# A change to a kernel

A Trainium2 kernel in Tile for eight cores. Each change is traced through the code before it is run; then its result is given, and at the end why.

## The inputs

From the reference program:

~~~python
kernel_name = 'mk_adj_ffn_d2_adj_r2_a02c66'
~~~

The reference program's inputs, by name, type and shape, before any split over the cores:

~~~text
x: bfloat16 [128, 64, 128]
adj: bfloat16 [128, 64, 64]
L0_gnn_W: bfloat16 [128, 128]
L0_gnn_a: bfloat16 [256, 1]
L0_ffn_Wr: bfloat16 [128, 8]
L0_ffn_W1s: bfloat16 [128, 512]
L0_ffn_b1s: bfloat16 [512]
L0_ffn_W2s: bfloat16 [512, 128]
L0_ffn_b2s: bfloat16 [128]
L0_ffn_W1p: bfloat16 [8, 128, 512]
L0_ffn_b1p: bfloat16 [8, 512]
L0_ffn_W2p: bfloat16 [8, 512, 128]
L0_ffn_b2p: bfloat16 [8, 128]
L1_gnn_W_t: bfloat16 [128, 128]
L1_gnn_b_t: bfloat16 [128]
L1_gnn_W_h: bfloat16 [128, 128]
L1_gnn_theta: bfloat16 [128, 128]
L1_ffn_Wg: bfloat16 [128, 8]
L1_ffn_bg: bfloat16 [8]
L1_ffn_W1: bfloat16 [8, 128, 256]
L1_ffn_b1: bfloat16 [8, 256]
L1_ffn_W2: bfloat16 [8, 256, 128]
L1_ffn_b2: bfloat16 [8, 128]
~~~

## The kernel

This version passes the check below.

~~~python
from contextlib import ExitStack
from concourse import mybir
from concourse.masks import make_identity
BF = mybir.dt.bfloat16
F32 = mybir.dt.float32
ACT = mybir.ActivationFunctionType
ALU = mybir.AluOpType
AX = mybir.AxisListType
D = 128
GR = [(0, 2), (2, 3), (5, 3)]
TIE = 2.0 ** -20
def input_shard_spec():
    ax = ("core_a", "core_b", "hbm")
    return {"x": (ax, None, None), "adj": (ax, None, None)}
def kernel(tc, ins, outs):
    nc = tc.nc
    out = outs[0]
    with ExitStack() as es:
        cp = es.enter_context(tc.sbuf_pool(name="const", bufs=1))
        hp = es.enter_context(tc.sbuf_pool(name="hid", bufs=3))
        pu = es.enter_context(tc.psum_pool(name="pu", bufs=2))
        pd = es.enter_context(tc.psum_pool(name="pd", bufs=2))
        pm = es.enter_context(tc.psum_pool(name="pm", bufs=2))
        def cst(shape, dt, name):
            return cp.tile(shape, dt, name=name)
        def pmt(shape, dt):
            return pm.tile(shape, dt, name="mm")
        x_v = ins["x"].rearrange("(k b) t d -> (b t) k d", b=2)
        adj_v = ins["adj"].rearrange("(k b) i j -> (b i) k j", b=2)
        x_sb = cst([128, 8, D], BF, "x")
        adj_sb = cst([128, 8, 64], BF, "adj")
        W_sb = cst([128, D], BF, "W0")
        a_sb = cst([128, 2], BF, "a0")
        Wr_sb = cst([128, 8], BF, "Wr")
        b1raw = cst([52, 128], BF, "b1raw")
        b2cat = cst([9, D], BF, "b2cat")
        W1 = cst([128, 9, 512], BF, "W1")
        W2 = cst([128, 9, 4, D], BF, "W2")
        G3 = cst([128, 3, D], BF, "G3")
        bt = cst([1, D], BF, "bt")
        Wg_sb = cst([128, 8], BF, "Wg")
        bg = cst([1, 8], BF, "bg")
        b2r = cst([8, D], BF, "b2r")
        V1 = cst([128, 8, 256], BF, "V1")
        V2 = cst([128, 8, 2, D], BF, "V2")
        def ldx(g):
            k0, n = GR[g]
            nc.sync.dma_start(x_sb[:, k0:k0 + n, :], x_v[:, k0:k0 + n, :])
        ldx(0)
        nc.scalar.dma_start(adj_sb[:], adj_v)
        nc.sync.dma_start(W_sb[:], ins["L0_gnn_W"][:, :])
        nc.sync.dma_start(a_sb[:], ins["L0_gnn_a"].rearrange("(c f) o -> f (c o)", c=2))
        ldx(1)
        ldx(2)
        nc.sync.dma_start(b1raw[0:4, :], ins["L0_ffn_b1s"].rearrange("(c f) -> c f", c=4))
        nc.sync.dma_start(b1raw[4:36, :], ins["L0_ffn_b1p"].rearrange("e (c f) -> (e c) f", c=4))
        nc.sync.dma_start(b1raw[36:52, :], ins["L1_ffn_b1"].rearrange("e (c f) -> (e c) f", c=2))
        nc.sync.dma_start(Wr_sb[:], ins["L0_ffn_Wr"][:, :])
        nc.sync.dma_start(W1[:, 0, :], ins["L0_ffn_W1s"][:, :])
        nc.sync.dma_start(W2[:, 0, :, :], ins["L0_ffn_W2s"].rearrange("(c f) d -> f c d", c=4))
        nc.sync.dma_start(b2cat[0:8, :], ins["L0_ffn_b2p"][:, :])
        nc.sync.dma_start(b2cat[8:9, :], ins["L0_ffn_b2s"].rearrange("(o d) -> o d", o=1))
        for e in range(8):
            nc.sync.dma_start(W1[:, 1 + e, :], ins["L0_ffn_W1p"][e, :, :])
            nc.sync.dma_start(W2[:, 1 + e, :, :], ins["L0_ffn_W2p"][e, :, :].rearrange("(c f) d -> f c d", c=4))
        nc.sync.dma_start(G3[:, 0, :], ins["L1_gnn_theta"][:, :])
        nc.sync.dma_start(G3[:, 1, :], ins["L1_gnn_W_t"][:, :])
        nc.sync.dma_start(G3[:, 2, :], ins["L1_gnn_W_h"][:, :])
        nc.sync.dma_start(bt[:], ins["L1_gnn_b_t"].rearrange("(o d) -> o d", o=1))
        nc.sync.dma_start(Wg_sb[:], ins["L1_ffn_Wg"][:, :])
        nc.sync.dma_start(bg[:], ins["L1_ffn_bg"].rearrange("(o d) -> o d", o=1))
        nc.sync.dma_start(b2r[:], ins["L1_ffn_b2"][:, :])
        nc.sync.dma_start(V1[:], ins["L1_ffn_W1"].rearrange("e d f -> d e f"))
        nc.sync.dma_start(V2[:], ins["L1_ffn_W2"].rearrange("e (c f) d -> f e c d", c=2))
        nc.scalar.preload_act_table_set("natural_log_exp_and_others")
        ident = cst([128, 128], BF, "ident")
        make_identity(nc, ident[:])
        eps6 = cst([128, 1], F32, "eps6")
        nc.vector.memset(eps6[:], 1e-6)
        eps5 = cst([128, 1], F32, "eps5")
        nc.vector.memset(eps5[:], 1e-5)
        mhalf = cst([128, 8], F32, "mhalf")
        nc.vector.memset(mhalf[:], -0.5)
        ones1 = cst([1, 128], BF, "ones1")
        nc.vector.memset(ones1[:], 1.0)
        P_bd = cst([128, 8, 128], BF, "Pbd")
        nc.gpsimd.memset(P_bd[:], 0.0)
        A_bd = cst([128, 8, 128], BF, "Abd")
        nc.gpsimd.memset(A_bd[:], 0.0)
        tie = cst([128, 8], F32, "tie")
        nc.gpsimd.iota(tie[:], pattern=[[1, 8]], base=0, channel_multiplier=0, allow_small_or_imprecise_dtypes=True)
        nc.gpsimd.tensor_scalar(tie[:], tie[:], -TIE, None, op0=ALU.mult)
        mT = [cst([9, 8, 128], BF, f"mT{i}") for i in range(2)]
        nc.gpsimd.memset(mT[0][:], 1.0)
        WT_ps = pmt([128, 128], BF)
        nc.tensor.transpose(WT_ps[:], W_sb[:], ident[:])
        WT = cst([128, 128], BF, "WT")
        nc.vector.tensor_copy(WT[:], WT_ps[:])
        wa_ps = pmt([128, 2], F32)
        nc.tensor.matmul(wa_ps[:], lhsT=WT[:], rhs=a_sb[:], start=True, stop=True)
        wa = cst([128, 2, 64], BF, "wa")
        nc.vector.tensor_copy(wa[:], wa_ps[:].unsqueeze(2).to_broadcast([128, 2, 64]))
        ladj = cst([128, 8, 64], F32, "ladj")
        xn = {}
        xT = {}
        for i in "abcd":
            xn[i] = cst([128, 8, D], BF, f"xn{i}")
            xT[i] = cst([128, 8, 128], BF, f"xT{i}")
        stt = cst([128, 4, 8, 6], F32, "stats")
        mvt = cst([128, 4, 8, 2], F32, "mv")
        rst = cst([128, 4, 8], F32, "rstd")
        x1 = cst([128, 8, D], F32, "x1")
        x2 = cst([128, 8, D], F32, "x2")
        x2m = cst([128, 8, D], F32, "x2m")
        x3 = cst([128, 8, D], F32, "x3")
        x4 = cst([128, 8, D], F32, "x4")
        yo = cst([128, 8, D], BF, "yo")
        def layernorm(g, src, l, fast=False):
            k0, n = GR[g]
            s = slice(k0, k0 + n)
            li = "abcd".index(l)
            for k in range(k0, k0 + n):
                nc.vector.bn_stats(stt[:, li, k, :], src[:, k, :])
            for k in range(k0, k0 + n):
                nc.vector.bn_aggr(mvt[:, li, k, :], stt[:, li, k, :])
            rs = rst[:, li, s]
            if fast:
                nc.scalar.activation(rs, mvt[:, li, s, 1], ACT.Ln, bias=eps5[:])
                nc.scalar.activation(rs, rs, ACT.Exp, scale=-0.5)
            else:
                nc.vector.tensor_scalar(rs, mvt[:, li, s, 1], 1e-5, None, op0=ALU.add)
                nc.gpsimd.tensor_tensor(rs, rs, mhalf[:, 0:n], op=ALU.pow)
            for k in range(k0, k0 + n):
                eng = nc.vector if (fast and k % 2 == 0) else nc.gpsimd
                eng.tensor_scalar(xn[l][:, k, :], src[:, k, :], mvt[:, li, k, 0:1], rst[:, li, k:k + 1],
                                  op0=ALU.subtract, op1=ALU.mult)
            ps = pmt([128, n, 128], BF)
            for k in range(n):
                nc.tensor.transpose(ps[:, k, :], xn[l][:, k0 + k, :], ident[:])
            nc.vector.tensor_copy(xT[l][:, s, :], ps[:])
        e_t = cst([128, 8, 64], F32, "e")
        rl = cst([128, 8, 64], F32, "rl")
        mx = cst([128, 8], F32, "mx")
        sm = cst([128, 8], F32, "sm")
        wh = cst([128, 8, D], BF, "wh")
        pt = cst([128, 8, 128], BF, "pt")
        def gnn0(g):
            k0, n = GR[g]
            s = slice(k0, k0 + n)
            nc.scalar.activation(ladj[:, s, :], adj_sb[:, s, :], ACT.Ln, bias=eps6[:], scale=1.0)
            layernorm(g, x_sb, "a", fast=True)
            xt = xT["a"]
            z = pmt([128, n, 64], F32)
            nc.tensor.matmul(z[0:64, :, :], lhsT=wa[:, 1, :], rhs=xt[:, s, 0:64], start=True, stop=False, skip_group_check=True)
            nc.tensor.matmul(z[64:128, :, :], lhsT=wa[:, 1, :], rhs=xt[:, s, 64:128], start=True, stop=False, skip_group_check=True)
            for k in range(n):
                nc.tensor.matmul(z[:, k, :], lhsT=xt[:, k0 + k, :], rhs=wa[:, 0, :], start=False, stop=(k == n - 1), skip_group_check=True)
            wh_ps = pd.tile([128, n, D], F32, name="dn")
            for k in range(n):
                nc.tensor.matmul(wh_ps[:, k, :], lhsT=xt[:, k0 + k, :], rhs=W_sb[:], start=True, stop=True)
            e = e_t[:, s, :]
            nc.scalar.activation(rl[:, s, :], z[:], ACT.Relu, scale=0.8)
            nc.vector.scalar_tensor_tensor(e, z[:], 0.2, ladj[:, s, :], op0=ALU.mult, op1=ALU.add)
            nc.vector.tensor_tensor(e, e, rl[:, s, :], op=ALU.add)
            nc.vector.tensor_reduce(mx[:, s], e, axis=AX.X, op=ALU.max)
            nc.vector.tensor_tensor(e, e, mx[:, s].unsqueeze(2).to_broadcast([128, n, 64]), op=ALU.subtract)
            for b in range(2):
                q = slice(64 * b, 64 * b + 64)
                nc.scalar.activation(P_bd[q, s, q], e_t[q, s, :], ACT.Exp)
            nc.scalar.copy(wh[:, s, :], wh_ps[:])
            pt_ps = pmt([128, n, 128], BF)
            for k in range(n):
                nc.tensor.transpose(pt_ps[:, k, :], P_bd[:, k0 + k, :], ident[:])
            nc.vector.tensor_copy(pt[:, s, :], pt_ps[:])
            nc.vector.tensor_reduce(sm[:, s], P_bd[:, s, :], axis=AX.X, op=ALU.add)
            nc.vector.reciprocal(sm[:, s], sm[:, s])
            o_ps = pu.tile([128, n, D], F32, name="up")
            for k in range(n):
                nc.tensor.matmul(o_ps[:, k, :], lhsT=pt[:, k0 + k, :], rhs=wh[:, k0 + k, :], start=True, stop=True)
            for k in range(n):
                nc.vector.scalar_tensor_tensor(x1[:, k0 + k, :], o_ps[:, k, :], sm[:, k0 + k:k0 + k + 1], x_sb[:, k0 + k, :], op0=ALU.mult, op1=ALU.add)
        AT = cst([128, 8, 128], BF, "AT")
        def adjnorm():
            nrm = cst([128, 8], F32, "nrm")
            nc.vector.tensor_reduce(nrm[:], adj_sb[:], axis=AX.X, op=ALU.add)
            nc.vector.tensor_scalar(nrm[:], nrm[:], 1e-6, None, op0=ALU.add)
            nc.gpsimd.tensor_tensor(nrm[:], nrm[:], mhalf[:], op=ALU.pow)
            for k in range(8):
                for b in range(2):
                    q = slice(b * 64, b * 64 + 64)
                    nc.gpsimd.tensor_scalar(A_bd[q, k, q], adj_sb[q, k, :], nrm[q, k:k + 1], None, op0=ALU.mult)
            for h in range(2):
                ps = pmt([128, 4, 128], BF)
                for k in range(4):
                    nc.tensor.transpose(ps[:, k, :], A_bd[:, h * 4 + k, :], ident[:])
                nc.vector.tensor_tensor(AT[:, h * 4:h * 4 + 4, :], ps[:],
                                        nrm[:, h * 4:h * 4 + 4].unsqueeze(2).to_broadcast([128, 4, 128]), op=ALU.mult)
        lg = [cst([128, 8, 8], F32, f"lg{i}") for i in range(2)]
        m8 = [cst([128, 8, 8], F32, f"m8{i}") for i in range(2)]
        mk = [cst([128, 8, 8], F32, f"mk{i}") for i in range(2)]
        mkb = [cst([128, 8, 8], BF, f"mkb{i}") for i in range(2)]
        cc_t = cst([128, 8], F32, "cc")
        dd_t = cst([128, 8, 8], F32, "dd")
        def router(g, i, xt, Wsb, bias):
            k0, n = GR[g]
            s = slice(k0, k0 + n)
            ps = pmt([128, n, 8], F32)
            for k in range(n):
                nc.tensor.matmul(ps[:, k, :], lhsT=xt[:, k0 + k, :], rhs=Wsb[:], start=True, stop=True)
            l = lg[i][:, s, :]
            nc.vector.tensor_tensor(l, ps[:], bias[:].unsqueeze(1).to_broadcast([128, n, 8]), op=ALU.add)
            for k in range(k0, k0 + n):
                nc.vector.max(m8[i][:, k, :], lg[i][:, k, :])
            m = mk[i][:, s, :]
            m2 = m8[i][:, s, 1:2].to_broadcast([128, n, 8])
            nc.vector.tensor_tensor(m, l, m2, op=ALU.is_ge)
            if i == 0:
                nc.vector.tensor_tensor(cc_t[:, s], m8[i][:, s, 0], m8[i][:, s, 1], op=ALU.add)
                d = dd_t[:, s, :]
                nc.vector.scalar_tensor_tensor(d, cc_t[:, s].unsqueeze(2).to_broadcast([128, n, 8]), -0.5, l, op0=ALU.mult, op1=ALU.add)
                nc.scalar.activation(d, d, ACT.Tanh)
                nc.vector.tensor_scalar(d, d, 0.5, 0.5, op0=ALU.mult, op1=ALU.add)
                nc.vector.tensor_tensor(m, m, d, op=ALU.mult)
            nc.gpsimd.tensor_copy(mkb[i][:, s, :], m)
            t_ps = pmt([8, n, 128], BF)
            for k in range(n):
                nc.tensor.transpose(t_ps[:, k, :], mkb[i][:, k0 + k, :], ident[:])
            nc.vector.tensor_copy(mT[i][0:8, s, :], t_ps[:])
        def expert(gs, xt, w1, w2, b1col, nch, extra=None):
            k0 = GR[gs[0]][0]
            n = sum(GR[g][1] for g in gs)
            T = n * 128
            hT = hp.tile([128, nch, 640], BF, name=f"hT{nch}")
            xf = xt[:, k0:k0 + n, :].rearrange("p k t -> p (k t)")
            for c in range(nch):
                up = pu.tile([128, 640], F32, name="up")
                for t0 in range(0, T, 512):
                    t1 = min(T, t0 + 512)
                    nc.tensor.matmul(up[:, t0:t1], lhsT=w1[:, c * 128:(c + 1) * 128], rhs=xf[:, t0:t1], start=True, stop=True)
                nc.scalar.activation(hT[:, c, 0:T], up[:, 0:T], ACT.Gelu, bias=b1T[:, b1col + c:b1col + c + 1], scale=1.0)
            res = []
            for g in gs:
                g0, gn = GR[g]
                dn = pd.tile([128, gn, D], F32, name="dn")
                for k in range(gn):
                    kk = g0 - k0 + k
                    for c in range(nch):
                        nc.tensor.matmul(dn[:, k, :], lhsT=hT[:, c, kk * 128:(kk + 1) * 128], rhs=w2[:, c, :],
                                         start=(c == 0), stop=(c == nch - 1 and extra is None))
                    if extra is not None:
                        nc.tensor.matmul(dn[:, k, :], lhsT=extra[0][:, g0 + k, :], rhs=extra[1][:], start=False, stop=True)
                res.append((g, dn))
            return res
        def l0_step(gs, e):
            if e < 0:
                for g, dn in expert(gs, xT["b"], W1[:, 0, :], W2[:, 0, :, :], 0, 4, extra=(mT[0], b2cat)):
                    k0, n = GR[g]
                    nc.vector.tensor_tensor(x2[:, k0:k0 + n, :], dn[:], x1[:, k0:k0 + n, :], op=ALU.add)
                return
            for g, dn in expert(gs, xT["b"], W1[:, 1 + e, :], W2[:, 1 + e, :, :], 4 + 4 * e, 4):
                k0, n = GR[g]
                for k in range(n):
                    kk = k0 + k
                    nc.vector.scalar_tensor_tensor(x2[:, kk, :], dn[:, k, :], mk[0][:, kk, e:e + 1], x2[:, kk, :], op0=ALU.mult, op1=ALU.add)
        def l1_step(gs, e):
            for g, dn in expert(gs, xT["d"], V1[:, e, :], V2[:, e, :, :], 36 + 2 * e, 2):
                k0, n = GR[g]
                for k in range(n):
                    kk = k0 + k
                    dst = yo if e == 7 else x4
                    nc.vector.scalar_tensor_tensor(dst[:, kk, :], dn[:, k, :], mk[1][:, kk, e:e + 1], x4[:, kk, :], op0=ALU.mult, op1=ALU.add)
        f_t = cst([128, 8, D], BF, "f")
        th_t = cst([128, 8, D], F32, "th")
        o_t = cst([128, 8, D], F32, "o")
        mn_t = cst([128, 8, D], F32, "mn")
        pre_t = cst([128, 8, D], F32, "pre")
        def gnn1(g):
            k0, n = GR[g]
            s = slice(k0, k0 + n)
            nc.gpsimd.tensor_scalar(x2m[:, s, :], x2[:, s, :], -2.0, None, op0=ALU.add)
            layernorm(g, x2, "c")
            xt = xT["c"]
            f_ps = pmt([128, n, D], F32)
            for k in range(n):
                nc.tensor.matmul(f_ps[:, k, :], lhsT=xt[:, k0 + k, :], rhs=G3[:, 0, :], start=True, stop=True)
            nc.vector.tensor_copy(f_t[:, s, :], f_ps[:])
            t_ps = pmt([128, n, D], F32)
            for k in range(n):
                nc.tensor.matmul(t_ps[:, k, :], lhsT=xt[:, k0 + k, :], rhs=G3[:, 1, :], start=True, stop=False)
                nc.tensor.matmul(t_ps[:, k, :], lhsT=ones1[:], rhs=bt[:], start=False, stop=True)
            th = th_t[:, s, :]
            nc.scalar.activation(th, t_ps[:], ACT.Tanh, scale=0.5)
            d_ps = pmt([128, n, D], F32)
            for k in range(n):
                nc.tensor.matmul(d_ps[:, k, :], lhsT=AT[:, k0 + k, :], rhs=f_t[:, k0 + k, :], start=True, stop=False)
                nc.tensor.matmul(d_ps[:, k, :], lhsT=xt[:, k0 + k, :], rhs=nWh[:], start=False, stop=True)
            h_ps = pmt([128, n, D], F32)
            for k in range(n):
                nc.tensor.matmul(h_ps[:, k, :], lhsT=xt[:, k0 + k, :], rhs=G3[:, 2, :], start=True, stop=True)
            o = o_t[:, s, :]
            mn = mn_t[:, s, :]
            nc.vector.scalar_tensor_tensor(th, th, 1.0, d_ps[:], op0=ALU.add, op1=ALU.mult)
            nc.vector.scalar_tensor_tensor(o, th, 0.5, h_ps[:], op0=ALU.mult, op1=ALU.add)
            nc.vector.tensor_scalar(mn, o, 0.0, 0.5, op0=ALU.min, op1=ALU.mult)
            nc.scalar.activation(mn, mn, ACT.Tanh, scale=-1.0)
            nc.vector.scalar_tensor_tensor(pre_t[:, s, :], o, 0.0, x2m[:, s, :], op0=ALU.max, op1=ALU.add)
            nc.vector.tensor_scalar(mn, mn, 1.0, None, op0=ALU.add)
            nc.vector.reciprocal(mn, mn)
            nc.vector.scalar_tensor_tensor(x3[:, s, :], mn, 2.0, pre_t[:, s, :], op0=ALU.mult, op1=ALU.add)
        def pre1(g):
            k0, n = GR[g]
            s = slice(k0, k0 + n)
            layernorm(g, x3, "d")
            router(g, 1, xT["d"], Wg_sb, bgt)
            y_ps = pmt([128, n, D], F32)
            for k in range(n):
                nc.tensor.matmul(y_ps[:, k, :], lhsT=mT[1][0:8, k0 + k, :], rhs=b2r[:], start=True, stop=True)
            nc.vector.tensor_tensor(x4[:, s, :], y_ps[:], x3[:, s, :], op=ALU.add)
        out_v = out.rearrange("(r k b) t d -> (b t) r k d", r=8, b=2)
        def exchange(i, k0, n):
            every = cst([128, 8, n, D], BF, f"every{i}")
            ev = every[:].rearrange("p r k d -> p r (k d)")
            with tc.collective(replica_groups=[list(range(8))], shared_outs=[ev], sems=1) as cc:
                (recv,) = cc.sems
                inc = cc.remote_dma_broadcast_einops(ev, yo[:, k0:k0 + n, :].rearrange("p k d -> p (k d)"), remote_sem=recv, repeat="R p f -> S p R f")
                cc.wait_inc(recv, inc, acquire=[ev])
            for r in range(8):
                nc.sync.dma_start(out_v[:, r, k0:k0 + n, :], every[:, r, :, :])
        gnn0(0)
        layernorm(0, x1, "b")
        gnn0(1)
        b1T_ps = pmt([128, 52], BF)
        nc.tensor.transpose(b1T_ps[:], b1raw[:], ident[0:52, 0:52])
        b1T = cst([128, 52], F32, "b1T")
        nc.vector.tensor_copy(b1T[:], b1T_ps[:])
        gnn0(2)
        router(0, 0, xT["b"], Wr_sb, tie)
        l0_step([0], -1)
        layernorm(1, x1, "b")
        router(1, 0, xT["b"], Wr_sb, tie)
        l0_step([0], 0)
        l0_step([1], -1)
        l0_step([1], 0)
        layernorm(2, x1, "b")
        router(2, 0, xT["b"], Wr_sb, tie)
        nWh = cst([128, D], BF, "nWh")
        nc.gpsimd.tensor_scalar(nWh[:], G3[:, 2, :], -1.0, None, op0=ALU.mult)
        bg_ps = pmt([128, 8], F32)
        nc.tensor.matmul(bg_ps[:], lhsT=ones1[:], rhs=bg[:], start=True, stop=True)
        bgt = cst([128, 8], F32, "bgt")
        nc.vector.tensor_tensor(bgt[:], bg_ps[:], tie[:], op=ALU.add)
        adjnorm()
        for e in range(1, 8):
            l0_step([0, 1], e)
        gnn1(0)
        gnn1(1)
        pre1(0)
        pre1(1)
        for e in range(-1, 8):
            l0_step([2], e)
        gnn1(2)
        pre1(2)
        for e in range(8):
            l1_step([0, 1], e)
        exchange(0, 0, 5)
        for e in range(8):
            l1_step([2], e)
        exchange(1, 5, 3)
~~~

## The check

Each version is built for the chip and then run in the instruction-level simulator with its race detector on. The run must end, and the outputs must be finite and agree with the reference within bounds. A version can fail by a data race, a semaphore race, a deadlock, NaN or inf, wrong values, a read of memory that it has not written, or a refusal by the build. The simulator fills memory that was never written with NaN and refuses most reads of bytes that still belong to an earlier tile. Tile gives a tile its slot at its first write; tiles of one tag take their slots in the order in which the code first writes them, while other ready work may be reordered; a deadlock over slots is found when the kernel is built.

## Change 1, to the kernel above

~~~diff
--- before.py
+++ after.py
@@ -6,29 +6,62 @@
 ACT = mybir.ActivationFunctionType
 ALU = mybir.AluOpType
 AX = mybir.AxisListType
+ENG = mybir.EngineType
 D = 128
-GR = [(0, 2), (2, 3), (5, 3)]
+GR = [(0, 2), (2, 4), (6, 2)]
 TIE = 2.0 ** -20
 def input_shard_spec():
     ax = ("core_a", "core_b", "hbm")
     return {"x": (ax, None, None), "adj": (ax, None, None)}
+class Weaver:
+    def __init__(self):
+        self.flags = {}
+        self.now = 0.0
+    def set(self, flag, lat=0.0):
+        self.flags[flag] = self.now + lat
+    def run(self, streams):
+        st = [[t, i, g, None] for i, (t, g) in enumerate(streams)]
+        while st:
+            ready = []
+            for s in st:
+                if s[3] is None:
+                    ready.append((s[0], s[1], s))
+                elif s[3] in self.flags:
+                    ready.append((max(s[0], self.flags[s[3]]), s[1], s))
+            assert ready, [s[3] for s in st]
+            t, _, s = min(ready, key=lambda r: r[:2])
+            self.now = max(self.now, t)
+            s[3] = None
+            try:
+                y = next(s[2])
+            except StopIteration:
+                st.remove(s)
+                continue
+            if isinstance(y, str):
+                s[0], s[3] = t, y
+            else:
+                s[0] = t + y
 def kernel(tc, ins, outs):
     nc = tc.nc
     out = outs[0]
     with ExitStack() as es:
         cp = es.enter_context(tc.sbuf_pool(name="const", bufs=1))
         hp = es.enter_context(tc.sbuf_pool(name="hid", bufs=3))
+        tp = es.enter_context(tc.sbuf_pool(name="tmp", bufs=3))
         pu = es.enter_context(tc.psum_pool(name="pu", bufs=2))
         pd = es.enter_context(tc.psum_pool(name="pd", bufs=2))
         pm = es.enter_context(tc.psum_pool(name="pm", bufs=2))
+        es.enter_context(tc.manual_schedule(engines={ENG.PE, ENG.Activation, ENG.DVE, ENG.Pool, ENG.SP}))
         def cst(shape, dt, name):
             return cp.tile(shape, dt, name=name)
         def pmt(shape, dt):
             return pm.tile(shape, dt, name="mm")
         x_v = ins["x"].rearrange("(k b) t d -> (b t) k d", b=2)
         adj_v = ins["adj"].rearrange("(k b) i j -> (b i) k j", b=2)
+        adj_b = ins["adj"].rearrange("(k b) i j -> b i k j", b=2)
         x_sb = cst([128, 8, D], BF, "x")
         adj_sb = cst([128, 8, 64], BF, "adj")
+        A_bd = cst([128, 8, 128], BF, "Abd")
         W_sb = cst([128, D], BF, "W0")
         a_sb = cst([128, 2], BF, "a0")
         Wr_sb = cst([128, 8], BF, "Wr")
@@ -43,35 +76,41 @@
         b2r = cst([8, D], BF, "b2r")
         V1 = cst([128, 8, 256], BF, "V1")
         V2 = cst([128, 8, 2, D], BF, "V2")
-        def ldx(g):
-            k0, n = GR[g]
-            nc.sync.dma_start(x_sb[:, k0:k0 + n, :], x_v[:, k0:k0 + n, :])
-        ldx(0)
-        nc.scalar.dma_start(adj_sb[:], adj_v)
-        nc.sync.dma_start(W_sb[:], ins["L0_gnn_W"][:, :])
-        nc.sync.dma_start(a_sb[:], ins["L0_gnn_a"].rearrange("(c f) o -> f (c o)", c=2))
-        ldx(1)
-        ldx(2)
-        nc.sync.dma_start(b1raw[0:4, :], ins["L0_ffn_b1s"].rearrange("(c f) -> c f", c=4))
-        nc.sync.dma_start(b1raw[4:36, :], ins["L0_ffn_b1p"].rearrange("e (c f) -> (e c) f", c=4))
+        def ldx(eng, g):
+            k0, n = GR[g]
+            eng.dma_start(x_sb[:, k0:k0 + n, :], x_v[:, k0:k0 + n, :])
+        def lda(eng, g):
+            k0, n = GR[g]
+            eng.dma_start(adj_sb[:, k0:k0 + n, :], adj_v[:, k0:k0 + n, :])
+        ldx(nc.sync, 0)
+        nc.scalar.dma_start(W_sb[:], ins["L0_gnn_W"][:, :])
+        lda(nc.sync, 0)
+        nc.scalar.dma_start(a_sb[:], ins["L0_gnn_a"].rearrange("(c f) o -> f (c o)", c=2))
+        ldx(nc.sync, 1)
+        lda(nc.sync, 1)
+        nc.sync.dma_start(Wr_sb[:], ins["L0_ffn_Wr"][:, :])
+        nc.sync.dma_start(b1raw[0:32, :], ins["L0_ffn_b1p"].rearrange("e (c f) -> (e c) f", c=4))
+        nc.sync.dma_start(b1raw[32:36, :], ins["L0_ffn_b1s"].rearrange("(c f) -> c f", c=4))
         nc.sync.dma_start(b1raw[36:52, :], ins["L1_ffn_b1"].rearrange("e (c f) -> (e c) f", c=2))
-        nc.sync.dma_start(Wr_sb[:], ins["L0_ffn_Wr"][:, :])
-        nc.sync.dma_start(W1[:, 0, :], ins["L0_ffn_W1s"][:, :])
-        nc.sync.dma_start(W2[:, 0, :, :], ins["L0_ffn_W2s"].rearrange("(c f) d -> f c d", c=4))
+        def lde(e):
+            w1 = ins["L0_ffn_W1s"][:, :] if e == 8 else ins["L0_ffn_W1p"][e, :, :]
+            w2 = ins["L0_ffn_W2s"] if e == 8 else ins["L0_ffn_W2p"][e, :, :]
+            nc.sync.dma_start(W1[:, e, :], w1)
+            nc.sync.dma_start(W2[:, e, :, :], w2.rearrange("(c f) d -> f c d", c=4))
+        lde(0)
+        lde(1)
+        ldx(nc.sync, 2)
+        lda(nc.sync, 2)
+        for e in range(2, 9):
+            lde(e)
         nc.sync.dma_start(b2cat[0:8, :], ins["L0_ffn_b2p"][:, :])
         nc.sync.dma_start(b2cat[8:9, :], ins["L0_ffn_b2s"].rearrange("(o d) -> o d", o=1))
-        for e in range(8):
-            nc.sync.dma_start(W1[:, 1 + e, :], ins["L0_ffn_W1p"][e, :, :])
-            nc.sync.dma_start(W2[:, 1 + e, :, :], ins["L0_ffn_W2p"][e, :, :].rearrange("(c f) d -> f c d", c=4))
-        nc.sync.dma_start(G3[:, 0, :], ins["L1_gnn_theta"][:, :])
-        nc.sync.dma_start(G3[:, 1, :], ins["L1_gnn_W_t"][:, :])
-        nc.sync.dma_start(G3[:, 2, :], ins["L1_gnn_W_h"][:, :])
+        for i, nm in enumerate(["theta", "W_t", "W_h"]):
+            nc.sync.dma_start(G3[:, i, :], ins["L1_gnn_" + nm][:, :])
         nc.sync.dma_start(bt[:], ins["L1_gnn_b_t"].rearrange("(o d) -> o d", o=1))
         nc.sync.dma_start(Wg_sb[:], ins["L1_ffn_Wg"][:, :])
         nc.sync.dma_start(bg[:], ins["L1_ffn_bg"].rearrange("(o d) -> o d", o=1))
         nc.sync.dma_start(b2r[:], ins["L1_ffn_b2"][:, :])
-        nc.sync.dma_start(V1[:], ins["L1_ffn_W1"].rearrange("e d f -> d e f"))
-        nc.sync.dma_start(V2[:], ins["L1_ffn_W2"].rearrange("e (c f) d -> f e c d", c=2))
         nc.scalar.preload_act_table_set("natural_log_exp_and_others")
         ident = cst([128, 128], BF, "ident")
         make_identity(nc, ident[:])
@@ -79,27 +118,24 @@
         nc.vector.memset(eps6[:], 1e-6)
         eps5 = cst([128, 1], F32, "eps5")
         nc.vector.memset(eps5[:], 1e-5)
-        mhalf = cst([128, 8], F32, "mhalf")
-        nc.vector.memset(mhalf[:], -0.5)
         ones1 = cst([1, 128], BF, "ones1")
         nc.vector.memset(ones1[:], 1.0)
+        onec = cst([128, 1], BF, "onec")
+        nc.vector.memset(onec[:], 1.0)
         P_bd = cst([128, 8, 128], BF, "Pbd")
-        nc.gpsimd.memset(P_bd[:], 0.0)
-        A_bd = cst([128, 8, 128], BF, "Abd")
-        nc.gpsimd.memset(A_bd[:], 0.0)
+        nc.vector.memset(P_bd[:], 0.0)
+        mhalf = cst([128, 8], F32, "mhalf")
+        nc.gpsimd.memset(mhalf[:], -0.5)
         tie = cst([128, 8], F32, "tie")
         nc.gpsimd.iota(tie[:], pattern=[[1, 8]], base=0, channel_multiplier=0, allow_small_or_imprecise_dtypes=True)
         nc.gpsimd.tensor_scalar(tie[:], tie[:], -TIE, None, op0=ALU.mult)
         mT = [cst([9, 8, 128], BF, f"mT{i}") for i in range(2)]
-        nc.gpsimd.memset(mT[0][:], 1.0)
-        WT_ps = pmt([128, 128], BF)
-        nc.tensor.transpose(WT_ps[:], W_sb[:], ident[:])
-        WT = cst([128, 128], BF, "WT")
-        nc.vector.tensor_copy(WT[:], WT_ps[:])
-        wa_ps = pmt([128, 2], F32)
-        nc.tensor.matmul(wa_ps[:], lhsT=WT[:], rhs=a_sb[:], start=True, stop=True)
+        W = Weaver()
+        b1T = cst([128, 52], F32, "b1T")
         wa = cst([128, 2, 64], BF, "wa")
-        nc.vector.tensor_copy(wa[:], wa_ps[:].unsqueeze(2).to_broadcast([128, 2, 64]))
+        nWh = cst([128, D], BF, "nWh")
+        bgt = cst([128, 8], F32, "bgt")
+        AT = cst([128, 8, 128], BF, "AT")
         ladj = cst([128, 8, 64], F32, "ladj")
         xn = {}
         xT = {}
@@ -115,86 +151,146 @@
         x3 = cst([128, 8, D], F32, "x3")
         x4 = cst([128, 8, D], F32, "x4")
         yo = cst([128, 8, D], BF, "yo")
+        def prep_wa():
+            WT_ps = pmt([128, 128], BF)
+            nc.tensor.transpose(WT_ps[:], W_sb[:], ident[:])
+            WT = cst([128, 128], BF, "WT")
+            nc.vector.tensor_copy(WT[:], WT_ps[:])
+            wa_ps = pmt([128, 2], F32)
+            nc.tensor.matmul(wa_ps[:], lhsT=WT[:], rhs=a_sb[:], start=True, stop=True)
+            nc.vector.tensor_copy(wa[:], wa_ps[:].unsqueeze(2).to_broadcast([128, 2, 64]))
+        def prep_b1():
+            b1T_ps = pmt([128, 52], BF)
+            nc.tensor.transpose(b1T_ps[:], b1raw[:], ident[0:52, 0:52])
+            nc.vector.tensor_copy(b1T[:], b1T_ps[:])
         def layernorm(g, src, l, fast=False):
             k0, n = GR[g]
             s = slice(k0, k0 + n)
             li = "abcd".index(l)
             for k in range(k0, k0 + n):
                 nc.vector.bn_stats(stt[:, li, k, :], src[:, k, :])
+                yield 0.2
             for k in range(k0, k0 + n):
                 nc.vector.bn_aggr(mvt[:, li, k, :], stt[:, li, k, :])
             rs = rst[:, li, s]
             if fast:
+                yield 0.2 + 0.08 * n
                 nc.scalar.activation(rs, mvt[:, li, s, 1], ACT.Ln, bias=eps5[:])
                 nc.scalar.activation(rs, rs, ACT.Exp, scale=-0.5)
+                yield 0.6
             else:
                 nc.vector.tensor_scalar(rs, mvt[:, li, s, 1], 1e-5, None, op0=ALU.add)
                 nc.gpsimd.tensor_tensor(rs, rs, mhalf[:, 0:n], op=ALU.pow)
+                yield 0.7 + 0.25 * n
             for k in range(k0, k0 + n):
-                eng = nc.vector if (fast and k % 2 == 0) else nc.gpsimd
+                eng = nc.vector if (g == 0 and fast and k % 2 == 0) else nc.gpsimd
                 eng.tensor_scalar(xn[l][:, k, :], src[:, k, :], mvt[:, li, k, 0:1], rst[:, li, k:k + 1],
                                   op0=ALU.subtract, op1=ALU.mult)
+            yield 0.4 if (g == 0 and fast) else 0.3 + 0.24 * n
             ps = pmt([128, n, 128], BF)
             for k in range(n):
                 nc.tensor.transpose(ps[:, k, :], xn[l][:, k0 + k, :], ident[:])
             nc.vector.tensor_copy(xT[l][:, s, :], ps[:])
+            yield 0.45 + 0.14 * n
         e_t = cst([128, 8, 64], F32, "e")
-        rl = cst([128, 8, 64], F32, "rl")
         mx = cst([128, 8], F32, "mx")
         sm = cst([128, 8], F32, "sm")
         wh = cst([128, 8, D], BF, "wh")
         pt = cst([128, 8, 128], BF, "pt")
+        def bc(v, n, m):
+            return v.unsqueeze(2).to_broadcast([128, n, m])
         def gnn0(g):
             k0, n = GR[g]
             s = slice(k0, k0 + n)
-            nc.scalar.activation(ladj[:, s, :], adj_sb[:, s, :], ACT.Ln, bias=eps6[:], scale=1.0)
-            layernorm(g, x_sb, "a", fast=True)
+            if g == 0:
+                prep_wa()
+            yield from layernorm(g, x_sb, "a", fast=g < 2)
+            if g < 2:
+                nc.scalar.activation(ladj[:, s, :], adj_sb[:, s, :], ACT.Ln, bias=eps6[:], scale=1.0)
             xt = xT["a"]
             z = pmt([128, n, 64], F32)
             nc.tensor.matmul(z[0:64, :, :], lhsT=wa[:, 1, :], rhs=xt[:, s, 0:64], start=True, stop=False, skip_group_check=True)
             nc.tensor.matmul(z[64:128, :, :], lhsT=wa[:, 1, :], rhs=xt[:, s, 64:128], start=True, stop=False, skip_group_check=True)
             for k in range(n):
                 nc.tensor.matmul(z[:, k, :], lhsT=xt[:, k0 + k, :], rhs=wa[:, 0, :], start=False, stop=(k == n - 1), skip_group_check=True)
-            wh_ps = pd.tile([128, n, D], F32, name="dn")
+            wh_ps = pmt([128, n, D], F32)
             for k in range(n):
                 nc.tensor.matmul(wh_ps[:, k, :], lhsT=xt[:, k0 + k, :], rhs=W_sb[:], start=True, stop=True)
             e = e_t[:, s, :]
-            nc.scalar.activation(rl[:, s, :], z[:], ACT.Relu, scale=0.8)
-            nc.vector.scalar_tensor_tensor(e, z[:], 0.2, ladj[:, s, :], op0=ALU.mult, op1=ALU.add)
-            nc.vector.tensor_tensor(e, e, rl[:, s, :], op=ALU.add)
+            nc.vector.tensor_scalar(e, z[:], 0.2, None, op0=ALU.mult)
+            nc.vector.tensor_tensor(e, e, z[:], op=ALU.max)
+            nc.vector.tensor_tensor(e, e, ladj[:, s, :], op=ALU.add)
             nc.vector.tensor_reduce(mx[:, s], e, axis=AX.X, op=ALU.max)
-            nc.vector.tensor_tensor(e, e, mx[:, s].unsqueeze(2).to_broadcast([128, n, 64]), op=ALU.subtract)
-            for b in range(2):
-                q = slice(64 * b, 64 * b + 64)
-                nc.scalar.activation(P_bd[q, s, q], e_t[q, s, :], ACT.Exp)
-            nc.scalar.copy(wh[:, s, :], wh_ps[:])
+            nc.vector.tensor_tensor(e, e, bc(mx[:, s], n, 64), op=ALU.subtract)
+            if g == 0:
+                nc.scalar.copy(wh[:, s, :], wh_ps[:])
+            else:
+                nc.vector.tensor_copy(wh[:, s, :], wh_ps[:])
+            yield 0.5 + 0.4 * n
+            if g == 0:
+                for b in range(2):
+                    q = slice(64 * b, 64 * b + 64)
+                    nc.scalar.activation(P_bd[q, s, q], e_t[q, s, :], ACT.Exp)
+                yield 0.7
+            else:
+                nc.scalar.activation(e, e, ACT.Tanh, scale=-0.5)
+                yield 0.5
+                nc.gpsimd.tensor_scalar(e, e, 1.0, None, op0=ALU.add)
+                yield 0.6
+                nc.vector.reciprocal(e, e)
+                yield 0.5
+                for b in range(2):
+                    q = slice(64 * b, 64 * b + 64)
+                    nc.gpsimd.tensor_scalar(P_bd[q, s, q], e_t[q, s, :], 2.0, -1.0, op0=ALU.mult, op1=ALU.add)
+                yield 0.6
             pt_ps = pmt([128, n, 128], BF)
             for k in range(n):
                 nc.tensor.transpose(pt_ps[:, k, :], P_bd[:, k0 + k, :], ident[:])
             nc.vector.tensor_copy(pt[:, s, :], pt_ps[:])
-            nc.vector.tensor_reduce(sm[:, s], P_bd[:, s, :], axis=AX.X, op=ALU.add)
-            nc.vector.reciprocal(sm[:, s], sm[:, s])
-            o_ps = pu.tile([128, n, D], F32, name="up")
+            yield 0.45 + 0.14 * n
+            s_ps = pmt([128, n], F32)
+            for k in range(n):
+                nc.tensor.matmul(s_ps[:, k:k + 1], lhsT=pt[:, k0 + k, :], rhs=onec[:], start=True, stop=True)
+            o_ps = pmt([128, n, D], F32)
             for k in range(n):
                 nc.tensor.matmul(o_ps[:, k, :], lhsT=pt[:, k0 + k, :], rhs=wh[:, k0 + k, :], start=True, stop=True)
+            nc.vector.reciprocal(sm[:, s], s_ps[:])
             for k in range(n):
                 nc.vector.scalar_tensor_tensor(x1[:, k0 + k, :], o_ps[:, k, :], sm[:, k0 + k:k0 + k + 1], x_sb[:, k0 + k, :], op0=ALU.mult, op1=ALU.add)
-        AT = cst([128, 8, 128], BF, "AT")
+            yield 0.4 + 0.2 * n
+            if g == 0:
+                prep_b1()
+            yield from layernorm(g, x1, "b", fast=g == 0)
+            W.set(f"l0{g}")
+            yield from router(g, 0, xT["b"], Wr_sb, tie)
         def adjnorm():
+            yield "l00"
+            nc.gpsimd.memset(A_bd[0:64, :, 64:128], 0.0)
+            nc.gpsimd.memset(A_bd[64:128, :, 0:64], 0.0)
+            for b in range(2):
+                q = slice(b * 64, b * 64 + 64)
+                nc.sync.dma_start(A_bd[q, :, q], adj_b[b])
+            nc.gpsimd.memset(mT[0][:], 1.0)
+            nc.sync.dma_start(V1[:], ins["L1_ffn_W1"].rearrange("e d f -> d e f"))
+            nc.sync.dma_start(V2[:], ins["L1_ffn_W2"].rearrange("e (c f) d -> f e c d", c=2))
+            yield "l01"
+            yield 2.0
             nrm = cst([128, 8], F32, "nrm")
-            nc.vector.tensor_reduce(nrm[:], adj_sb[:], axis=AX.X, op=ALU.add)
+            nc.vector.tensor_reduce(nrm[:], A_bd[:], axis=AX.X, op=ALU.add)
             nc.vector.tensor_scalar(nrm[:], nrm[:], 1e-6, None, op0=ALU.add)
             nc.gpsimd.tensor_tensor(nrm[:], nrm[:], mhalf[:], op=ALU.pow)
-            for k in range(8):
-                for b in range(2):
-                    q = slice(b * 64, b * 64 + 64)
-                    nc.gpsimd.tensor_scalar(A_bd[q, k, q], adj_sb[q, k, :], nrm[q, k:k + 1], None, op0=ALU.mult)
+            nc.gpsimd.tensor_tensor(A_bd[:], A_bd[:], bc(nrm[:], 8, 128), op=ALU.mult)
+            nc.gpsimd.tensor_scalar(nWh[:], G3[:, 2, :], -1.0, None, op0=ALU.mult)
+            yield 7.0
             for h in range(2):
                 ps = pmt([128, 4, 128], BF)
                 for k in range(4):
                     nc.tensor.transpose(ps[:, k, :], A_bd[:, h * 4 + k, :], ident[:])
-                nc.vector.tensor_tensor(AT[:, h * 4:h * 4 + 4, :], ps[:],
-                                        nrm[:, h * 4:h * 4 + 4].unsqueeze(2).to_broadcast([128, 4, 128]), op=ALU.mult)
+                nc.vector.tensor_tensor(AT[:, h * 4:h * 4 + 4, :], ps[:], bc(nrm[:, h * 4:h * 4 + 4], 4, 128), op=ALU.mult)
+                yield 1.0
+            bg_ps = pmt([128, 8], F32)
+            nc.tensor.matmul(bg_ps[:], lhsT=ones1[:], rhs=bg[:], start=True, stop=True)
+            nc.vector.tensor_tensor(bgt[:], bg_ps[:], tie[:], op=ALU.add)
         lg = [cst([128, 8, 8], F32, f"lg{i}") for i in range(2)]
         m8 = [cst([128, 8, 8], F32, f"m8{i}") for i in range(2)]
         mk = [cst([128, 8, 8], F32, f"mk{i}") for i in range(2)]
@@ -209,66 +305,110 @@
                 nc.tensor.matmul(ps[:, k, :], lhsT=xt[:, k0 + k, :], rhs=Wsb[:], start=True, stop=True)
             l = lg[i][:, s, :]
             nc.vector.tensor_tensor(l, ps[:], bias[:].unsqueeze(1).to_broadcast([128, n, 8]), op=ALU.add)
+            yield 0.3
             for k in range(k0, k0 + n):
                 nc.vector.max(m8[i][:, k, :], lg[i][:, k, :])
             m = mk[i][:, s, :]
             m2 = m8[i][:, s, 1:2].to_broadcast([128, n, 8])
             nc.vector.tensor_tensor(m, l, m2, op=ALU.is_ge)
+            yield 0.2
             if i == 0:
                 nc.vector.tensor_tensor(cc_t[:, s], m8[i][:, s, 0], m8[i][:, s, 1], op=ALU.add)
                 d = dd_t[:, s, :]
-                nc.vector.scalar_tensor_tensor(d, cc_t[:, s].unsqueeze(2).to_broadcast([128, n, 8]), -0.5, l, op0=ALU.mult, op1=ALU.add)
+                nc.vector.scalar_tensor_tensor(d, bc(cc_t[:, s], n, 8), -0.5, l, op0=ALU.mult, op1=ALU.add)
+                yield 0.3
                 nc.scalar.activation(d, d, ACT.Tanh)
+                yield 0.3
                 nc.vector.tensor_scalar(d, d, 0.5, 0.5, op0=ALU.mult, op1=ALU.add)
                 nc.vector.tensor_tensor(m, m, d, op=ALU.mult)
+            W.set(f"mk{i}{g}")
             nc.gpsimd.tensor_copy(mkb[i][:, s, :], m)
+            yield 0.8
             t_ps = pmt([8, n, 128], BF)
             for k in range(n):
                 nc.tensor.transpose(t_ps[:, k, :], mkb[i][:, k0 + k, :], ident[:])
             nc.vector.tensor_copy(mT[i][0:8, s, :], t_ps[:])
-        def expert(gs, xt, w1, w2, b1col, nch, extra=None):
+            yield 0.4 + 0.14 * n
+            W.set(f"mT{i}{g}")
+        hts = {0: cst([128, 3, 4, 768], BF, "h0"), 1: cst([128, 3, 2, 768], BF, "h1")}
+        def combine(layer, g, e, dn):
+            k0, n = GR[g]
+            s = slice(k0, k0 + n)
+            if layer == 0 and e == 8:
+                nc.vector.tensor_tensor(x2[:, s, :], dn[:], x2[:, s, :], op=ALU.add)
+                W.set(f"x2{g}", 0.8)
+                return
+            if layer == 1 and e == 7:
+                for k in range(n):
+                    kk = k0 + k
+                    nc.vector.scalar_tensor_tensor(yo[:, kk, :], dn[:, k, :], mk[1][:, kk, e:e + 1], x4[:, kk, :], op0=ALU.mult, op1=ALU.add)
+                W.set(f"yo{g}", 0.8)
+                return
+            tmp = tp.tile([128, n, D], F32, name="tmp")
+            nc.vector.tensor_tensor(tmp[:], dn[:], bc(mk[layer][:, s, e], n, D), op=ALU.mult)
+            acc = x4 if layer else x2
+            src = x1 if layer == 0 and e == 0 else acc
+            nc.gpsimd.tensor_tensor(acc[:, s, :], src[:, s, :], tmp[:], op=ALU.add)
+        def downs(layer, gs, e, h, hi):
+            nch = 2 if layer else 4
+            w2 = V2[:, e, :, :] if layer else W2[:, e, :, :]
             k0 = GR[gs[0]][0]
-            n = sum(GR[g][1] for g in gs)
-            T = n * 128
-            hT = hp.tile([128, nch, 640], BF, name=f"hT{nch}")
-            xf = xt[:, k0:k0 + n, :].rearrange("p k t -> p (k t)")
-            for c in range(nch):
-                up = pu.tile([128, 640], F32, name="up")
-                for t0 in range(0, T, 512):
-                    t1 = min(T, t0 + 512)
-                    nc.tensor.matmul(up[:, t0:t1], lhsT=w1[:, c * 128:(c + 1) * 128], rhs=xf[:, t0:t1], start=True, stop=True)
-                nc.scalar.activation(hT[:, c, 0:T], up[:, 0:T], ACT.Gelu, bias=b1T[:, b1col + c:b1col + c + 1], scale=1.0)
-            res = []
             for g in gs:
                 g0, gn = GR[g]
                 dn = pd.tile([128, gn, D], F32, name="dn")
+                ex = layer == 0 and e == 8
                 for k in range(gn):
-                    kk = g0 - k0 + k
+                    t = slice((g0 - k0 + k) * 128, (g0 - k0 + k + 1) * 128)
                     for c in range(nch):
-                        nc.tensor.matmul(dn[:, k, :], lhsT=hT[:, c, kk * 128:(kk + 1) * 128], rhs=w2[:, c, :],
-                                         start=(c == 0), stop=(c == nch - 1 and extra is None))
-                    if extra is not None:
-                        nc.tensor.matmul(dn[:, k, :], lhsT=extra[0][:, g0 + k, :], rhs=extra[1][:], start=False, stop=True)
-                res.append((g, dn))
-            return res
-        def l0_step(gs, e):
-            if e < 0:
-                for g, dn in expert(gs, xT["b"], W1[:, 0, :], W2[:, 0, :, :], 0, 4, extra=(mT[0], b2cat)):
-                    k0, n = GR[g]
-                    nc.vector.tensor_tensor(x2[:, k0:k0 + n, :], dn[:], x1[:, k0:k0 + n, :], op=ALU.add)
-                return
-            for g, dn in expert(gs, xT["b"], W1[:, 1 + e, :], W2[:, 1 + e, :, :], 4 + 4 * e, 4):
-                k0, n = GR[g]
-                for k in range(n):
-                    kk = k0 + k
-                    nc.vector.scalar_tensor_tensor(x2[:, kk, :], dn[:, k, :], mk[0][:, kk, e:e + 1], x2[:, kk, :], op0=ALU.mult, op1=ALU.add)
-        def l1_step(gs, e):
-            for g, dn in expert(gs, xT["d"], V1[:, e, :], V2[:, e, :, :], 36 + 2 * e, 2):
-                k0, n = GR[g]
-                for k in range(n):
-                    kk = k0 + k
-                    dst = yo if e == 7 else x4
-                    nc.vector.scalar_tensor_tensor(dst[:, kk, :], dn[:, k, :], mk[1][:, kk, e:e + 1], x4[:, kk, :], op0=ALU.mult, op1=ALU.add)
+                        nc.tensor.matmul(dn[:, k, :], lhsT=h[:, hi, c, t], rhs=w2[:, c, :], start=(c == 0), stop=(c == nch - 1 and not ex))
+                        last = k == gn - 1 and c == nch - 1
+                        if c == nch - 1 and ex:
+                            nc.tensor.matmul(dn[:, k, :], lhsT=mT[0][:, g0 + k, :], rhs=b2cat[:], start=False, stop=True)
+                        if last:
+                            combine(layer, g, e, dn)
+                        yield
+            return
+        def main(steps):
+            pend = None
+            pn = 0
+            cnt = [0, 0]
+            for layer, gs, e, waits in steps:
+                for f in waits:
+                    if f not in W.flags and pend is not None:
+                        for _ in pend:
+                            pass
+                        pend = None
+                    yield f
+                nch = 2 if layer else 4
+                w1 = V1[:, e, :] if layer else W1[:, e, :]
+                b0 = 36 + 2 * e if layer else 4 * e
+                k0 = GR[gs[0]][0]
+                n = sum(GR[g][1] for g in gs)
+                T = n * 128
+                h = hts[layer]
+                hi = cnt[layer] % 3
+                cnt[layer] += 1
+                xf = xT["d" if layer else "b"][:, k0:k0 + n, :].rearrange("p k t -> p (k t)")
+                for c in range(nch):
+                    up = pu.tile([128, 1024], F32, name="up")
+                    for t0 in range(0, T, 512):
+                        t1 = min(T, t0 + 512)
+                        nc.tensor.matmul(up[:, t0:t1], lhsT=w1[:, c * 128:(c + 1) * 128], rhs=xf[:, t0:t1], start=True, stop=True)
+                    nc.scalar.activation(h[:, hi, c, 0:T], up[:, 0:T], ACT.Gelu, bias=b1T[:, b0 + c:b0 + c + 1], scale=1.0)
+                    if pend is not None:
+                        q = -(-pn // (nch - c)) if c < nch - 1 else pn
+                        for _ in range(q):
+                            next(pend, None)
+                        pn -= q
+                    yield 0.144 + T * 0.000833
+                if pend is not None:
+                    for _ in pend:
+                        pass
+                pend = downs(layer, gs, e, h, hi)
+                pn = n * nch
+                yield f"mk{layer}{gs[-1]}"
+            for _ in pend:
+                pass
         f_t = cst([128, 8, D], BF, "f")
         th_t = cst([128, 8, D], F32, "th")
         o_t = cst([128, 8, D], F32, "o")
@@ -277,41 +417,49 @@
         def gnn1(g):
             k0, n = GR[g]
             s = slice(k0, k0 + n)
+            yield f"x2{g}"
+            yield from layernorm(g, x2, "c")
             nc.gpsimd.tensor_scalar(x2m[:, s, :], x2[:, s, :], -2.0, None, op0=ALU.add)
-            layernorm(g, x2, "c")
             xt = xT["c"]
             f_ps = pmt([128, n, D], F32)
             for k in range(n):
                 nc.tensor.matmul(f_ps[:, k, :], lhsT=xt[:, k0 + k, :], rhs=G3[:, 0, :], start=True, stop=True)
             nc.vector.tensor_copy(f_t[:, s, :], f_ps[:])
+            yield 0.2
             t_ps = pmt([128, n, D], F32)
             for k in range(n):
                 nc.tensor.matmul(t_ps[:, k, :], lhsT=xt[:, k0 + k, :], rhs=G3[:, 1, :], start=True, stop=False)
                 nc.tensor.matmul(t_ps[:, k, :], lhsT=ones1[:], rhs=bt[:], start=False, stop=True)
             th = th_t[:, s, :]
             nc.scalar.activation(th, t_ps[:], ACT.Tanh, scale=0.5)
+            yield 0.5 + 0.2 * n
             d_ps = pmt([128, n, D], F32)
             for k in range(n):
                 nc.tensor.matmul(d_ps[:, k, :], lhsT=AT[:, k0 + k, :], rhs=f_t[:, k0 + k, :], start=True, stop=False)
                 nc.tensor.matmul(d_ps[:, k, :], lhsT=xt[:, k0 + k, :], rhs=nWh[:], start=False, stop=True)
+            th = th_t[:, s, :]
+            nc.vector.scalar_tensor_tensor(th, th, 1.0, d_ps[:], op0=ALU.add, op1=ALU.mult)
+            yield 0.3
             h_ps = pmt([128, n, D], F32)
             for k in range(n):
                 nc.tensor.matmul(h_ps[:, k, :], lhsT=xt[:, k0 + k, :], rhs=G3[:, 2, :], start=True, stop=True)
             o = o_t[:, s, :]
             mn = mn_t[:, s, :]
-            nc.vector.scalar_tensor_tensor(th, th, 1.0, d_ps[:], op0=ALU.add, op1=ALU.mult)
             nc.vector.scalar_tensor_tensor(o, th, 0.5, h_ps[:], op0=ALU.mult, op1=ALU.add)
+            yield 0.1
             nc.vector.tensor_scalar(mn, o, 0.0, 0.5, op0=ALU.min, op1=ALU.mult)
+            yield 0.3 + 0.35 * n
             nc.scalar.activation(mn, mn, ACT.Tanh, scale=-1.0)
             nc.vector.scalar_tensor_tensor(pre_t[:, s, :], o, 0.0, x2m[:, s, :], op0=ALU.max, op1=ALU.add)
+            yield 0.3 + 0.12 * n
             nc.vector.tensor_scalar(mn, mn, 1.0, None, op0=ALU.add)
             nc.vector.reciprocal(mn, mn)
+            yield 0.1
             nc.vector.scalar_tensor_tensor(x3[:, s, :], mn, 2.0, pre_t[:, s, :], op0=ALU.mult, op1=ALU.add)
-        def pre1(g):
-            k0, n = GR[g]
-            s = slice(k0, k0 + n)
-            layernorm(g, x3, "d")
-            router(g, 1, xT["d"], Wg_sb, bgt)
+            yield 0.3
+            yield from layernorm(g, x3, "d")
+            W.set(f"l1{g}")
+            yield from router(g, 1, xT["d"], Wg_sb, bgt)
             y_ps = pmt([128, n, D], F32)
             for k in range(n):
                 nc.tensor.matmul(y_ps[:, k, :], lhsT=mT[1][0:8, k0 + k, :], rhs=b2r[:], start=True, stop=True)
@@ -326,43 +474,23 @@
                 cc.wait_inc(recv, inc, acquire=[ev])
             for r in range(8):
                 nc.sync.dma_start(out_v[:, r, k0:k0 + n, :], every[:, r, :, :])
-        gnn0(0)
-        layernorm(0, x1, "b")
-        gnn0(1)
-        b1T_ps = pmt([128, 52], BF)
-        nc.tensor.transpose(b1T_ps[:], b1raw[:], ident[0:52, 0:52])
-        b1T = cst([128, 52], F32, "b1T")
-        nc.vector.tensor_copy(b1T[:], b1T_ps[:])
-        gnn0(2)
-        router(0, 0, xT["b"], Wr_sb, tie)
-        l0_step([0], -1)
-        layernorm(1, x1, "b")
-        router(1, 0, xT["b"], Wr_sb, tie)
-        l0_step([0], 0)
-        l0_step([1], -1)
-        l0_step([1], 0)
-        layernorm(2, x1, "b")
-        router(2, 0, xT["b"], Wr_sb, tie)
-        nWh = cst([128, D], BF, "nWh")
-        nc.gpsimd.tensor_scalar(nWh[:], G3[:, 2, :], -1.0, None, op0=ALU.mult)
-        bg_ps = pmt([128, 8], F32)
-        nc.tensor.matmul(bg_ps[:], lhsT=ones1[:], rhs=bg[:], start=True, stop=True)
-        bgt = cst([128, 8], F32, "bgt")
-        nc.vector.tensor_tensor(bgt[:], bg_ps[:], tie[:], op=ALU.add)
-        adjnorm()
-        for e in range(1, 8):
-            l0_step([0, 1], e)
-        gnn1(0)
-        gnn1(1)
-        pre1(0)
-        pre1(1)
-        for e in range(-1, 8):
-            l0_step([2], e)
-        gnn1(2)
-        pre1(2)
-        for e in range(8):
-            l1_step([0, 1], e)
-        exchange(0, 0, 5)
-        for e in range(8):
-            l1_step([2], e)
-        exchange(1, 5, 3)
+        def ex01():
+            yield "yo1"
+            exchange(0, 0, 6)
+        def ex2():
+            yield "yo2"
+            exchange(1, 6, 2)
+        def mainstream():
+            yield "l00"
+            steps = [(0, [0], e, []) for e in range(4)]
+            steps += [(0, [1], e, ["l01"] if e == 0 else []) for e in range(4)]
+            steps += [(0, [0, 1], e, []) for e in range(4, 8)]
+            steps += [(0, [0, 1], 8, ["mT00", "mT01"])]
+            steps += [(0, [2], e, ["l02"] if e == 0 else ["mT02"] if e == 8 else []) for e in range(9)]
+            steps += [(1, [0, 1], e, ["l10", "l11"] if e == 0 else []) for e in range(8)]
+            steps += [(1, [2], e, ["l12"] if e == 0 else []) for e in range(8)]
+            yield from main(steps)
+        W.run([
+            (0.0, gnn0(0)), (0.0, mainstream()), (0.5, gnn0(1)), (0.0, adjnorm()), (9.0, gnn0(2)),
+            (0.0, gnn1(0)), (0.0, gnn1(1)), (0.0, gnn1(2)), (0.0, ex01()), (0.0, ex2()),
+        ])
~~~

### Trace

1. The diff, hunk by hunk.
 - `GR` becomes (0,2), (2,4), (6,2). A `Weaver` class orders emission at build time. A `tmp` pool and `manual_schedule` are added.
 - Loads: `lda` per group, W1/W2 slots reordered (shared expert at 8), `b1raw` rows reordered, V1/V2 loads moved into `adjnorm`.
 - Constants: `A_bd` memset moved, `onec` added, `mT[0]` memset moved.
 - `layernorm`, `gnn0`, `router`, `gnn1` and `adjnorm` become generators. `gnn0` drops `rl`, gains `if g < 2` around the `ladj` write, and replaces Exp by Tanh for groups 1 and 2.
 - Experts: `hts` replaces the rotating hidden tiles, `up` grows to 1024 columns, and `combine` uses `tmp` and Pool.
 - The tail of direct calls becomes streams; the exchanges become 6 and 2 columns.

2. PSUM space. `pu` takes [128, 1024] F32 = 4 KiB = two banks, times two slots = four. `pd` at most [128, 4, 128] F32 = 2 KiB, times two = two. `pm` has a largest tile of 2 KiB, times two = two. The total is eight banks, which the Trainium skill's PSUM page gives as the whole. Each `up` matmul stays within columns 0–511 or 512–767, so none crosses a bank. It fits exactly.

3. Can slots of tag `mm` lock between streams? In `gnn0`, `z` and `wh_ps` are both read before `yield 0.5 + 0.4 * n`. `pt_ps` is copied before its yield; `s_ps` and `o_ps` are consumed before theirs. In `gnn1`, `f_ps`, `t_ps`, `d_ps` and `h_ps` each have their reader emitted before the following yield. No `mm` tile is open across a yield, so a third allocation always follows the emitted readers of the one it replaces. For `up`, the Gelu follows at once. For `dn`, `combine` runs on the last matmul before the group loop opens another. No cycle shows.

4. Weight and bias indices. `lde(e)` puts expert e in slot e and the shared one in 8. `b1raw[0:32]` holds the routed rows, 32:36 the shared ones, 36:52 layer 1. `b0 = 4 * e` gives 0, 16 for e = 4, and 32 for e = 8; layer 1 uses 36 to 50. They agree. `b2cat` row 8 meets row 8 of `mT[0]`, left at 1.0 by the memset after flag `l00`, and the router copies rows 0:8 later, after its yields of 0.3, 0.2, 0.3, 0.3 and 0.8. That closes.

5. Is `x2` seeded? Layer 0, e = 0 uses `src = x1` and writes `acc` = `x2`; e = 1..7 accumulate; e = 8 adds `dn`. Yes. `tmp` is written by DVE from PSUM and read by Pool from SBUF, so Pool never touches PSUM.

6. Is `x4` seeded before the first layer-1 `combine`? For group 1 the seed is emitted at l11 + 0.3 + 0.2 + 0.8 + 0.96 = 2.26. The main stream issues two ups at 0.784 each, then needs the next step's last chunk: 1.57 + 0.784 = 2.35. The seed is ahead by 0.09. Group 0 is two columns and runs earlier. For group 2 the main stream is occupied by eight steps of about 1.57, so its seed has time as well. This is narrow but in order.

7. The Tanh form. With y = -d/2, 1 + tanh(y) = 2/(1 + e^d); its reciprocal times 2 minus 1 is e^d. Masked entries saturate: tanh is at most 1, and for d ≤ 0 tanh(y) is at least 0, so the divisor is not zero. The formula is sound for finite `e`.

8. `adjnorm`. The off-diagonal blocks are zeroed by Pool and the diagonal ones filled by DMA from `adj_b`, so all of `A_bd` is written. `tensor_reduce` over 128 columns gives the row sum. The scale by `nrm` before and after the transpose equals the former result. `mhalf` is now memset on Pool and read there. Closed.

9. `ladj`: who writes each column? Before, the Ln ran for every group. Now:
 `if g < 2:`
 `nc.scalar.activation(ladj[:, s, :], adj_sb[:, s, :], ACT.Ln, ...)`
 Group 0 has s = 0:2, group 1 has s = 2:6, group 2 has s = 6:8 and skips the line.

10. Is 6:8 written elsewhere? In SBUF `adjnorm` writes `nrm`, `A_bd`, `AT`, `nWh`, `bgt`, `mT[0]`, `V1` and `V2`, none of them `ladj`. `lda(nc.sync, 2)` loads `adj_sb[:, 6:8, :]`, but that is the raw adjacency, and with `nrm` now taken from `A_bd` nothing reads those columns. The tile comes from `cst`, in a pool with one slot per name, without a memset.

11. Is 6:8 read? In `gnn0(2)`, `nc.vector.tensor_tensor(e, e, ladj[:, s, :], op=ALU.add)` has no guard on g, and the stream `(9.0, gnn0(2))` always runs. So 128 partitions × 2 × 64 F32 elements are read that no instruction has written. With NaN fill, `e`, `mx`, `P_bd[:, 6:8]`, `x1` and the output columns 6:8 would follow. No ordering changes this, since the writer does not exist.

12. Weighing. Build-side places (PSUM total, slots, operand engines) close on the printed lines. The unwritten columns of `ladj` are certain on every schedule and met in the middle of layer 0, ahead of any output comparison. The forecast is a failure at the read of `ladj[:, 6:8, :]`; the next most likely label for the same event is NaN found on the way.

Verdict before the run: it reads memory that it has not written, or goes out of bounds (chance of passing: 3 in 100).

### Result

The version read memory that it had not written, or went out of bounds.

~~~text
concourse.bass_interp.WorkerFailure: Worker process crashed during simulation: 1 (exit code 1), 2 (exit code 1), 3 (exit code 1), 4 (exit code 1), 5 (exit code 1), 6 (exit code 1), 7 (exit code 1), 8 (exit code 1)
Worker 1 raised RuntimeError: Attempt to read data for sbuf tensor ladj_198 (id: 38) accessed memory that's uninitialized
(The other workers' errors are in this exception's `raised`, and on stderr.)
~~~

## Trying a fix

Steps 9 to 11 found this fault: the message's `ladj_198` is `ladj`, whose columns 6:8 `if g < 2:` leaves unwritten. A repair must supply their Ln; letting group 1 write 2:8 does so before the Gelu stream and keeps the guard.

~~~diff
--- before.py
+++ after.py
@@ -207,5 +207,6 @@
             yield from layernorm(g, x_sb, "a", fast=g < 2)
             if g < 2:
-                nc.scalar.activation(ladj[:, s, :], adj_sb[:, s, :], ACT.Ln, bias=eps6[:], scale=1.0)
+                a = slice(k0, 8 if g == 1 else k0 + n)
+                nc.scalar.activation(ladj[:, a, :], adj_sb[:, a, :], ACT.Ln, bias=eps6[:], scale=1.0)
             xt = xT["a"]
             z = pmt([128, n, 64], F32)
~~~

Group 0 writes 0:2 and group 1 writes 2:8, so all eight columns have a writer. Group 1 reaches it near 4.7, and group 2 starts at 9.0, so the write is emitted first. Its source load is emitted before all streams and waits on no compute, so no cycle arises. The x4 seeds precede their combines by small margins. The remaining risk is a hidden fault in the untested second half or the exchanges. Chance of passing: 86 in 100.

The patched version passed the check.

The pass confirms that the missing writer of columns 6:8 was the fault and that no second one stops the check; the patched version was not run on a chip. The patch cures it. Of the x4 seeds that the try calls close, only group 1's has a small margin, 0.09; by the `yield` values those of groups 0 and 2 are emitted more than 4 units ahead of their first layer-1 combines. The patch adds a wait: the Ln of group 1, and the Scalar work behind it, now also waits for `lda(nc.sync, 2)`, queued after `lde(0)` and `lde(1)`. Dropping the guard is another place to mend, with an Ln amid the Gelus.

## Why change 1 failed

The rule that decides is the checker's: a version can fail by a read of memory that it has not written, as this add's read of `ladj[:, 6:8, :]` is. It stands under "The check". Before the change `gnn0` ran the Ln without a guard, so each group wrote the columns that it later added. On a chip the add would take whatever bytes SBUF holds in place of log-adjacency, so the attention of group 2 would be wrong there too (not run).

The trace in hindsight. The forecast was right, and steps 9 to 11 decided it. Step 3 stands: recounted through `layernorm`, `gnn0`, `router`, `adjnorm` and `gnn1`, every `mm` tile has its reader emitted before the next yield. Step 6 rests on the `yield` values, from which `Weaver.run` fixes the emission order; it omits the wait for `mk11`, but that flag is set 0.5 after `l11`, before the two ups end at 1.57, so its count holds. The patched version keeps those lines and passes, which bears out the order of the seed, and steps 2, 4, 5, 7 and 8 as well, for the simulator. No second fault was named.

To carry over. When a per-group write gains a guard such as `if g < 2:`, list the column ranges that the remaining trips write and compare them with those that the unguarded reads still cover.
